# A change to a kernel

A Trainium2 kernel in raw Bass for eight cores. Each change is traced through the code before it is run; then its result is given, and at the end why.

## The inputs

From the reference program:

~~~python
kernel_name = 'mk_seq_postln_d1_jaxref_1024_f1c22a'
~~~

The reference program's inputs, by name, type and shape, before any split over the cores:

~~~text
L0_attn_src: float32 [2, 8192, 1024]
L0_attn_ln1_g: float32 [1024]
L0_attn_ln1_b: float32 [1024]
L0_attn_ln2_g: float32 [1024]
L0_attn_ln2_b: float32 [1024]
L0_attn_W1: float32 [1024, 4096]
L0_attn_b1: float32 [4096]
L0_attn_W2: float32 [4096, 1024]
L0_attn_b2: float32 [1024]
L0_ffn_Wg: float32 [8, 1024]
L0_ffn_bg: float32 [8]
L0_ffn_w1: float32 [8, 2048, 1024]
L0_ffn_w2: float32 [8, 1024, 1024]
~~~

## The kernel

This version passes the check below. Parts that the changes do not touch are left out, as marked.

~~~python
import numpy as np
import ml_dtypes
import concourse.bass as bass
import concourse.mybir as mybir
from concourse.bass_utils import run_bass_kernel_spmd
F32 = mybir.dt.float32
BF16 = mybir.dt.bfloat16
I32 = mybir.dt.int32
U32 = mybir.dt.uint32
AF = mybir.ActivationFunctionType
ALU = mybir.AluOpType
AX = mybir.AxisListType
NCORES = 8
T = 2048
HALO = 256
TH = T + 2 * HALO
D = 1024
DC = 8
H = 16
S = 8192
DFF = 4096
NHC = DFF // 128
NT = T // 128
NKT = TH // 128
NB = NT // 2
E = 8
MDFF = 2048
LN_EPS = 1e-5
CAP = 640
CT = CAP // 128
CH = CAP // 2
NSLOT = E * CAP
ROW = 1088
BIG = 4096.0
W_CT = 512
W_F = 520
W_S = 528
W_T = 536
PRE = (1, 4)
NOS = 5
SBUF_BASE = 16512
SBUF_END = 229376 - 64
class Ctr:
    def __init__(self, nc, name):
        self.h = nc.alloc_semaphore(name)
        self.n = 0
    def inc(self, instr, k=1):
        instr.then_inc(self.h, k)
        self.n += k
        return (self.h, self.n)
    def now(self):
        return (self.h, self.n)
class Bump:
    def __init__(self, lo, hi):
        self.at, self.hi = lo, hi
    def take(self, nbytes):
        o = (self.at + 31) // 32 * 32
        self.at = o + nbytes
        assert self.at <= self.hi, (self.at, self.hi)
        return o
class Builder:
# ... lines 62 to 64 left out
        self.te, self.ve, self.se, self.sy, self.ge = nc.tensor, nc.vector, nc.scalar, nc.sync, nc.gpsimd
# ... lines 66 to 75 left out
    def wait(self, eng, *toks):
        for tok in toks:
            if tok is None:
                continue
            h, n = tok
            key = (eng.engine, id(h))
            if self.seen.get(key, 0) >= n:
                continue
            self.seen[key] = n
            eng.wait_ge(h, n)
    def dram(self):
        nc = self.nc
        def ext(name, shape, dt=F32):
            return nc.dram_tensor(name, shape, dt, kind="ExternalInput").ap()
# ... lines 90 to 100 left out
        self.d_sut = ext("sut", [128, 128], BF16)
        self.d_vones = ext("vones", [128, NKT], BF16)
        self.d_misc = ext("misc", [128, 48])
        self.d_out = nc.dram_tensor("out", [T, D], F32, kind="ExternalOutput").ap()
        self.d_y = nc.dram_tensor("y_d", [T, D], F32, kind="Internal").ap()
        self.d_acc = nc.dram_tensor("acc_d", [T, D], F32, kind="Internal").ap()
        self.d_pw1 = nc.dram_tensor("pw1_d", [len(PRE), 128, DC, MDFF], BF16, kind="Internal").ap()
        self.d_pw2 = nc.dram_tensor("pw2_d", [len(PRE), 128, DC, D], BF16, kind="Internal").ap()
        self.d_xg = nc.dram_tensor("xg_d", [NSLOT, ROW // 2], I32, kind="Internal").ap()
    def sbuf(self):
        nc = self.nc
        def at(name, shape, dt, off):
            return nc.alloc_sbuf_tensor_at(name, shape, dt, offset=off).ap()
        cb = Bump(SBUF_BASE, SBUF_BASE + 4352)
        def con(name, shape, dt):
            n = int(np.prod(shape[1:])) * (2 if dt == BF16 else 4)
            return at(name, shape, dt, cb.take(n))
# ... lines 118 to 125 left out
        self.MISC = con("misc_s", [128, 48], F32)
        self.VONES = con("vones_s", [128, NKT], BF16)
        self.CTALL = con("ctall_s", [128, NT, E], F32)
        self.NEGM = con("negm_s", [128, 1], F32)
        self.MROW = con("mrow_s", [128, 1], F32)
# ... lines 131 to 162 left out
        RO = W2O + 65536
# ... lines 164 to 172 left out
        RA = nb.at
# ... lines 174 to 179 left out
        self.ES = at("es", [128, 4, 1280], BF16, x.take(4 * 2560))
        self.TMP = at("tmpa", [128, 2, 256], F32, x.take(2 * 1024))
        self.ONESF = at("onesf_s", [1, 128], F32, x.take(512))
        self.IDENTF = at("identf_s", [128, 128], F32, x.take(512))
# ... lines 184 to 192 left out
        self.SB = [at(f"sb{k}", [128, D], F32, b.take(4096)) for k in range(2)]
        assert u3 + 4096 + 2 * 2176 + 2048 <= sfo and b.at <= sfo + 4 * 4096
        b.at = sfo + 4 * 4096
        self.UT = at("ut", [128, DC, 256], BF16, b.take(4096))
# ... lines 197 to 223 left out
        self.PS = nc.alloc_psum_tensor("ps", [128, 8, 512], F32).ap()
        self.PSB = self.PS.bitcast(BF16)
    def sems(self):
        nc = self.nc
        self.sT, self.sV, self.sS, self.sP = (Ctr(nc, "s_" + x) for x in "tvsp")
        self.cC = Ctr(nc, "c_const")
        self.cI = Ctr(nc, "c_ident")
# ... lines 231 to 252 left out
    def preload_set(self, name):
        from concourse.hw_specs import get_activation_tables
        names = list(get_activation_tables(self.nc.m.arch).keys())
        self.se.add_instruction(mybir.InstLoadActFuncSet(
            name=self.nc.get_next_instruction_name(), act_func_set_id=names.index(name),
            ins=[], outs=[]))
    def stats(self, k, src):
        ve, sV = self.ve, self.sV
        ve.bn_stats(self.ST[k][:, 0:6], src[:, 0:512])
        self.wait(ve, sV.inc(ve.bn_stats(self.ST[k][:, 6:12], src[:, 512:1024])))
        self.wait(ve, sV.inc(ve.bn_aggr(self.MV[k], self.ST[k])))
        return sV.inc(ve.tensor_scalar_add(self.VE[k], self.MV[k][:, 1:2], LN_EPS))
    def rstd(self, k, v_ve):
        self.wait(self.ge, v_ve)
        return self.sP.inc(self.ge.tensor_tensor(self.RS[k], self.VE[k], self.MH, ALU.pow))
    def key_blocks(self, kts, hp, n, bank, col):
        mm = None
        for x, kt in enumerate(kts):
            for j in range(n):
                c = col + 128 * (n * x + j)
                mm = self.te.matmul(self.PSB[:, bank, c:c + 128], self.VTOK[:, kt % 7, hp + j, 1:129], self.IDENT,
                                    is_transpose=True, start=True, stop=True)
        return self.sT.inc(mm)
    def key_copy(self, eng, ctr, kts, hp, n, bank, col, *toks):
        self.wait(eng, *toks)
        k = len(kts)
        dst = self.SRCB[:, kts[0] % 7:kts[0] % 7 + k, hp:hp + n, :]
        src = self.PSB[:, bank, col:col + 128 * n * k].rearrange("p (k c n) -> p k c n", k=k, c=n)
        return ctr.inc(eng.tensor_copy(dst, src) if eng is self.ve else eng.copy(dst, src))
    def load_sf(self, kt, *free):
        sy = self.sy
        self.wait(sy, *free)
        self.sf_tok[kt] = self.cSF[kt % 7].inc(
            sy.dma_start(out=self.SF[:, kt % 7], in_=self.d_srcP[128 * kt:128 * kt + 128, :]), 16)
    def build_v(self, kt, *free):
        ge, sl = self.ge, kt % 7
        self.wait(ge, *free)
        self.wait(ge, self.sf_tok[kt], self.v_const)
        ge.tensor_copy(self.VTOK[:, sl, :, 0:130:129], self.VONES[:, kt:kt + 1].unsqueeze(1).broadcast_to([128, 8, 2]))
        self.vt_tok[kt] = self.sP.inc(ge.tensor_copy(
            self.VTOK[:, sl, :, 1:129], self.SF[:, kt % 7].rearrange("p (c n) -> p c n", c=8)))
    def load_w(self, i):
        if i < 8:
            r = self.d_w1.rearrange("(c p) n -> p c n", p=128)
            self.w1_tok = self.cW1.inc(self.ge.dma_start(out=self.W1[:, i, :], in_=r[:, i, :]), 16)
        else:
            j = 4 * (i - 8)
            r = self.d_w2.rearrange("(c p) n -> p c n", p=128)
            g = max(0, i - 13)
            self.w2_tok[g] = self.cW2[g].inc(self.ge.dma_start(out=self.W2[:, j:j + 4, :], in_=r[:, j:j + 4, :]), 16)
    def prologue(self):
        te, ve, se, sy, ge = self.te, self.ve, self.se, self.sy, self.ge
        self.k_tok, self.sf_tok, self.vt_tok, self.w2_tok = {}, {}, {}, {}
        rows = self.d_srcP[0:640, :].rearrange("(k p) n -> p k n", p=128)
        PARTS = ((0, 2), (2, 4), (4, 8))
        def load_part(x):
            lo, hi = (128 * h for h in PARTS[x])
            return self.cF[x].inc(sy.dma_start(out=self.SF[:, 0:5, lo:hi], in_=rows[:, :, lo:hi]), 16)
        d_f = [load_part(0)]
        v_ident = self.cI.inc(sy.dma_start(out=self.IDENT, in_=self.d_ident), 16)
        d_f.append(load_part(1))
        self.cC.inc(sy.dma_start(out=self.VONES, in_=self.d_vones), 16)
        self.v_const = self.cC.inc(sy.dma_start(out=self.TRI, in_=self.d_tri), 16)
        d_f.append(load_part(2))
        for kt in range(5):
            self.sf_tok[kt] = d_f[2]
        for kt in (5, 6):
            self.load_sf(kt)
        def cast(eng, ctr, x, k0, k1):
            h0, h1 = PARTS[x]
            self.wait(eng, d_f[x])
            return ctr.inc(eng.tensor_copy(
                self.VTOK[:, k0:k1, h0:h1, 1:129],
                self.SF[:, k0:k1, 128 * h0:128 * h1].rearrange("p k (c n) -> p k c n", n=128)))
        ve.memset(self.ONESF, 1.0)
        ve.memset(self.ONESB, 1.0)
        ve.memset(self.MH, -0.5)
        ve.memzero(self.CZ)
        ve.memset(self.CO, 1.0)
        v_a = cast(ve, self.sV, 0, 0, 3)
        p_a = cast(ge, self.sP, 0, 3, 5)
        self.wait(ve, v_ident)
        v_id = self.sV.inc(ve.tensor_copy(self.IDENTF, self.IDENT))
        self.preload_set("exp_and_others")
        p_b = cast(ge, self.sP, 1, 0, 5)
        self.wait(ge, self.v_const)
        p_one = self.sP.inc(ge.tensor_copy(self.VTOK[:, 0:5, :, 0:130:129],
                                           self.VONES[:, 0:5].unsqueeze(2).unsqueeze(3).broadcast_to([128, 5, 8, 2])))
        self.va_tok = (v_a, p_one)
        for kt in range(5):
            self.vt_tok[kt] = cast(ge, self.sP, 2, kt, kt + 1)
        for kt in (7, 8):
            self.load_sf(kt, v_a, self.vt_tok[kt - 7])
        self.build_v(5)
        self.wait(te, v_a, v_ident)
        t0 = self.key_blocks((0, 1, 2), 0, 2, 0, 0)
        self.wait(te, p_a)
        t1 = self.key_blocks((3, 4), 0, 2, 1, 0)
        k_a = (self.key_copy(se, self.sS, (0, 1, 2), 0, 2, 0, 0, t0), self.key_copy(ve, self.sV, (3, 4), 0, 2, 1, 0, t1))
        self.wait(te, *k_a)
        t = self.sT.inc(te.matmul(self.PS[:, 5, :], self.SRCB[0:64, 2, 0, :], self.SRCB[0:64, 0:4, 0, :],
                                  start=True, stop=True))
        self.wait(te, p_b)
        t0 = self.key_blocks((0, 1, 2), 2, 2, 6, 0)
        t1 = self.key_blocks((3, 4), 2, 2, 7, 0)
        self.wait(ve, t)
        v_m = self.sV.inc(ve.tensor_reduce(self.MROW, self.PS[:, 5, :], AX.X, ALU.max))
        self.k_b = (self.key_copy(se, self.sS, (0, 1, 2), 2, 2, 6, 0, t0),
                    self.key_copy(ve, self.sV, (3, 4), 2, 2, 7, 0, t1))
        def offset():
            self.wait(te, v_m, v_id)
            t = self.sT.inc(te.matmul(self.PS[0:1, 5, 0:128], self.MROW, self.IDENTF, is_transpose=True,
                                      start=True, stop=True))
            self.wait(ve, t)
            v = self.sV.inc(ve.tensor_reduce(self.MROW[0:1, :], self.PS[0:1, 5, 0:128], AX.X, ALU.max))
            self.wait(te, v)
            t = self.sT.inc(te.matmul(self.PS[:, 5, 0:1], self.ONESF, self.MROW[0:1, :], start=True, stop=True))
            self.wait(ve, t)
            return self.sV.inc(ve.tensor_scalar(self.NEGM, self.PS[:, 5, 0:1], -1.0, 24.0, ALU.mult, ALU.add))
        self.offset = offset
    def attention(self):
        te, ve, se, sy, ge = self.te, self.ve, self.se, self.sy, self.ge
        sT, sV, sS, sP = self.sT, self.sV, self.sS, self.sP
        PS, ES = self.PS, self.ES
        NU = NT * 8
        t_qk, t_pv, s_ex, v_mk, v_ev, t_kb = {}, {}, {}, {}, {}, {}
        self.wait(ve, self.v_const)
        tri = self.TRI.unsqueeze(1).broadcast_to([128, 2, 2, 128])
        def qk(n):
            i, hp = divmod(n, 8)
            b0 = 3 * (n % 2)
            if i == 0 and hp in (2, 4):
                self.wait(te, *(self.k_b if hp == 2 else self.k_c))
            if i > 0:
                self.wait(te, self.k_tok[i + 4, hp])
            if n >= 2:
                self.wait(te, s_ex[n - 2])
            mm = t_e4 = None
            for j, hf in ((4, 0), (1, 1), (0, 0), (2, 1), (1, 0), (3, 1), (2, 0), (4, 1), (3, 0), (0, 1)):
                col = 896 * hf + 128 * j
                if (j, hf) == (0, 1):
                    self.wait(te, t_e4)
                mm = te.matmul(PS[:, b0 + col // 512, col % 512:col % 512 + 128],
                               self.SRCB[64 * hf:64 * hf + 64, (i + j) % 7, hp, :],
                               self.SRCB[64 * hf:64 * hf + 64, (i + 2) % 7, hp, :],
                               start=True, stop=True)
                if t_e4 is None:
                    t_e4 = sT.inc(mm)
            t_qk[n] = sT.inc(mm)
        def ex(n):
            b0 = 3 * (n % 2)
            self.wait(se, t_qk[n])
            if n >= 4:
                self.wait(se, t_pv[n - 4])
            src = bass.AP(PS.tensor, PS.offset + 512 * b0, [[4096, 128], [896, 2], [1, 640]])
            s_ex[n] = sS.inc(se.activation(ES[:, n % 4, :].rearrange("p (h k) -> p h k", h=2), src, AF.Exp,
                                           bias=self.NEGM))
        def second_half(x):
            kts = ((0, 1), (2, 3), (4,))[x]
            self.wait(te, self.vt_tok[4], *(self.k_b if x == 0 else self.k_c))
            t = self.key_blocks(kts, 4, 4, 7, 0)
            self.k_c = (self.key_copy(ve, sV, kts, 4, 4, 7, 0, t),)
        def key_part(n):
            i, hp = divmod(n, 8)
            kt = i + 5
            if hp % 2 or kt >= NKT:
                return
            h0, nk = ((0, 0), (0, 3), (3, 3), (6, 2))[hp // 2] if i == 0 else (hp, 2)
            if nk:
                self.wait(te, self.vt_tok[kt])
                t_kb[group(n)] = h0, nk, self.key_blocks((kt,), h0, nk, 6 + group(n) % 2, 520)
        def mask(n):
            self.wait(ve, s_ex[n])
            e = bass.AP(ES.tensor, ES.offset + (n % 4) * 1280, [[5120, 128], [640, 2], [512, 2], [1, 128]])
            v_mk[n] = sV.inc(ve.tensor_mul(e, e, tri))
        def group(n):
            i, hp = divmod(n, 8)
            return 4 * i + hp // 2
        def pv(n):
            i, hp = divmod(n, 8)
            g = group(n)
            bank = 6 + g % 2
            if i == 0 and hp == 0:
                self.wait(te, *self.va_tok, *self.k_b)
            if i > 0 or hp == 4:
                self.wait(te, self.vt_tok[i + 4])
            if hp % 2 == 0 and g >= 2:
                self.wait(te, v_ev[g - 2])
            if g == 1:
                self.wait(te, *self.k_c)
            key_part(n)
            self.wait(te, v_mk[n])
            mm = None
            for hf in range(2):
                c0 = 130 * (hp % 2) + 65 * hf
                for j in range(5):
                    mm = te.matmul(PS[:, bank, c0:c0 + 65],
                                   ES[:, n % 4, 640 * hf + 128 * j:640 * hf + 128 * j + 128],
                                   self.VTOK[:, (i + j) % 7, hp, 65 * hf:65 * hf + 65],
                                   start=(j == 0), stop=(j == 4))
            t_pv[n] = sT.inc(mm)
        def load_consts():
            for out, in_ in ((self.SUT, self.d_sut), (self.B1T, self.d_b1T), (self.MISC, self.d_misc),
                             (self.WG, self.d_wgT.rearrange("(c p) e -> p c e", p=128)),
                             (self.BG, self.d_bg.broadcast_to([128, E]))):
                self.c2_tok = self.cG1.inc(sy.dma_start(out=out, in_=in_), 16)
            self.cG1.inc(sy.dma_start(out=self.G1, in_=self.d_rows[0:1, :].broadcast_to([128, D])), 16)
            self.g1_tok = self.cG1.inc(sy.dma_start(out=self.B1, in_=self.d_rows[1:2, :].broadcast_to([128, D])), 16)
        def evict(n):
            i, hp = divmod(n, 8)
            if hp % 2 == 0:
                return
            g = group(n)
            bank, k, nh = 6 + g % 2, g % 2, 4
            h0 = 2 * (hp - 1)
            self.wait(ve, t_pv[n])
            if g in t_kb:
                b0, nk, tok = t_kb[g]
                tok = self.key_copy(ve, sV, (i + 5,), b0, nk, bank, 520, tok)
                for h in range(b0, b0 + nk):
                    self.k_tok[i + 5, h] = tok
            base, pairs = PS.offset + 512 * bank, nh // 2
            sums = bass.AP(PS.tensor, base, [[4096, 128], [130, pairs], [129, 2]])
            vals = bass.AP(PS.tensor, base + 1, [[4096, 128], [130, pairs], [64, 2], [1, 64]])
            rd = self.RD[k][:, 0:nh].rearrange("p (c h) -> p c h", h=2)
            self.wait(ve, sV.inc(ve.reciprocal(rd, sums)))
            tmp = self.TMP[:, k, 0:64 * nh].rearrange("p (c h d) -> p c h d", h=2, d=64)
            v_ev[g] = sV.inc(ve.tensor_mul(tmp, vals, rd.unsqueeze(3).broadcast_to([128, pairs, 2, 64])))
            self.wait(ve, v_ev[g], self.sf_tok[i + 2], self.vt_tok[i + 2])
            y = self.SF[:, (i + 2) % 7, 64 * h0:64 * (h0 + nh)]
            v = sV.inc(ve.tensor_add(y, y, self.TMP[:, k, 0:64 * nh]))
            if hp == 7:
                self.wait(sy, v)
                self.ys_tok[i] = self.cYS[i % 3].inc(
                    sy.dma_start(out=self.d_y[128 * i:128 * i + 128, :], in_=self.SF[:, (i + 2) % 7]), 16)
                if i == 0:
                    load_consts()
                if i >= 1 and i + 8 < NKT:
                    self.load_sf(i + 8, self.ys_tok[i - 1])
                if i in (3, 4):
                    self.load_u(i - 3)
                if i == 13:
                    self.load_u(2, self.vt_tok[NKT - 1])
        self.ys_tok = {}
        self.u_tok, self.p_r1, self.v_u, self.s_ub, self.t_ut, self.s_ut = {}, {}, {}, {}, {}, {}
        self.x_bank3 = None
        prep = {}
        for t in (0, 1):
            for x, go in enumerate(self.prep_steps(t)):
                prep[NU - 44 + 16 * t + 3 * x] = go
        for n in range(NU + 3):
            if n in (2, 3, 4):
                second_half(n - 2)
            if n < NU:
                if n != 1:
                    qk(n)
                if n == 0:
                    v_negm = self.offset()
                    self.wait(te, v_negm)
                    self.wait(se, v_negm)
                    qk(1)
                ex(n)
            if 0 <= n - 1 < NU:
                mask(n - 1)
            if 0 <= n - 2 < NU:
                pv(n - 2)
            if 0 <= n - 3 < NU:
                evict(n - 3)
            if n in prep:
                prep[n]()
            if n % 8 == 2 and n < NU and n // 8 + 6 < NKT:
                i = n // 8
                self.build_v(i + 6, t_pv[8 * i - 1] if i >= 1 else None)
            if n % 8 == 3 and n // 8 < 14:
                self.load_w(n // 8)
            if n == NU - 10:
                self.prep_cast(0, ge, sP)
            if n == NU - 4:
                self.prep_cast(1, ge, sP, self.ys_tok[11])
            if n == NU:
                self.wait(te, s_ex[NU - 2])
                for t in (0, 1):
                    self.prep_ut(t, self.vt_tok[NKT - 1], bank=2 - t)
        self.t_attn = t_pv[NU - 1]
        self.s_attn = s_ex[NU - 1]
        self.v_attn = sV.now()
    def load_u(self, t, *free):
        sy = self.sy
        self.wait(sy, self.ys_tok[t], *free)
        self.u_tok[t] = self.cU[t % 4].inc(sy.dma_start(out=self.U[t % 4], in_=self.d_y[128 * t:128 * t + 128, :]), 16)
    def load_sb(self, t, *free):
        sy = self.sy
        self.wait(sy, *free)
        self.sbl_tok[t] = self.cSB[t % 2].inc(
            sy.dma_start(out=self.SB[t % 2], in_=self.d_srcP[HALO + 128 * t:HALO + 128 * t + 128, :]), 16)
    def add_sb(self, t):
        ve = self.ve
        self.wait(ve, self.sbl_tok[t], self.g2_tok)
        self.v_sba[t] = self.sV.inc(ve.tensor_add(self.SB[t % 2], self.SB[t % 2], self.B2L))
    def prep_steps(self, t):
        ve, sV = self.ve, self.sV
        k, u = t % 2, self.U[t % 4]
        def half(x):
            self.wait(ve, self.u_tok[t])
            self.v_bs = sV.inc(ve.bn_stats(self.ST[k][:, 6 * x:6 * x + 6], u[:, 512 * x:512 * x + 512]))
        def moments():
            self.wait(ve, self.v_bs)
            self.wait(ve, sV.inc(ve.bn_aggr(self.MV[k], self.ST[k])))
            self.p_r1[t] = self.rstd(k, sV.inc(ve.tensor_scalar_add(self.VE[k], self.MV[k][:, 1:2], LN_EPS)))
        def centre():
            self.wait(ve, self.g1_tok)
            self.v_c1 = sV.inc(ve.scalar_tensor_tensor(u, u, self.MV[k][:, 0:1], self.G1, ALU.subtract, ALU.mult))
        def scale():
            self.wait(ve, self.v_c1, self.p_r1[t])
            self.v_u[t] = sV.inc(ve.scalar_tensor_tensor(u, u, self.RS[k], self.B1, ALU.mult, ALU.add))
        return [lambda: half(0), lambda: half(1), moments, centre, scale]
    def prep(self, t):
        for go in self.prep_steps(t):
            go()
    def prep_cast(self, t, eng=None, ctr=None, *free):
        eng, ctr = eng or self.se, ctr or self.sS
        self.wait(eng, self.v_u[t], self.t_ut.get(t - 1), self.vt_tok[NKT - 1], *free)
        dst, src = self.UBF1 if t == 1 else self.UBF, self.U[t % 4]
        self.s_ub[t] = ctr.inc(eng.copy(dst, src) if eng is self.se else eng.tensor_copy(dst, src))
    def transpose8(self, src, *toks, bank=3):
        te = self.te
        self.wait(te, *toks)
        if bank == 3:
            self.wait(te, self.x_bank3)
        mm = None
        for dc in range(DC):
            mm = te.matmul(self.PSB[:, bank, 128 * dc:128 * dc + 128], src[:, 128 * dc:128 * dc + 128], self.IDENT,
                           is_transpose=True, start=True, stop=True)
        return self.sT.inc(mm)
    def prep_ut(self, t, *free, bank=3):
        se = self.se
        self.t_ut[t] = self.transpose8(self.UBF1 if t == 1 else self.UBF, self.s_ub[t], bank=bank)
        self.wait(se, self.t_ut[t], *free)
        c = 128 * (t % 2)
        self.s_ut[t] = self.sS.inc(
            se.copy(self.UT[:, :, c:c + 128], self.PSB[:, bank, :].rearrange("p (c n) -> p c n", c=DC)))
        if bank == 3:
            self.x_bank3 = self.s_ut[t]
    def post(self, t):
        ve, se, sy, sV = self.ve, self.se, self.sy, self.sV
        k, u = 2 + t % 2, self.U[t % 4]
        b = 4 + 2 * (t % 2)
        self.wait(ve, self.t_f2[t], self.s_ub[t])
        self.v_f2[t] = sV.inc(ve.tensor_add(u, u, self.PS[:, b:b + 2, :].rearrange("p b n -> p (b n)")))
        self.wait(ve, self.v_f2[t])
        p = self.rstd(k, self.stats(k, u))
        self.wait(ve, sV.inc(ve.scalar_tensor_tensor(u, u, self.MV[k][:, 0:1], self.G2, ALU.subtract, ALU.mult)))
        self.wait(ve, p, self.v_sba[t])
        self.v_sb[t] = sV.inc(ve.scalar_tensor_tensor(u, u, self.RS[k], self.SB[t % 2], ALU.mult, ALU.add))
        self.wait(ve, self.v_sb[t])
        p = self.rstd(k, self.stats(k, u))
        self.wait(ve, p)
        self.v_x1[t] = sV.inc(ve.tensor_scalar(u, u, self.MV[k][:, 0:1], self.RS[k], ALU.subtract, ALU.mult))
        self.wait(sy, self.v_x1[t])
        self.ac_tok[t] = self.cAC[t % 4].inc(sy.dma_start(out=self.d_acc[128 * t:128 * t + 128, :], in_=u), 16)
        if t + 2 < NT:
            self.load_sb(t + 2, self.v_sb[t])
    def hi_cast(self, t):
        se = self.se
        self.wait(se, self.v_x1[t], self.sc_tok.get(t - 2), self.xi_tok if t % 2 else None)
        self.s_hi[t] = self.sS.inc(se.copy(self.HI[t % 2][:, 0:D], self.U[t % 4]))
    def low(self, t):
        ve = self.ve
        self.wait(ve, self.s_hi[t], self.t_lo.get(t - 1))
        self.v_lo[t] = self.sV.inc(ve.tensor_sub(self.LO, self.U[t % 4], self.HI[t % 2][:, 0:D]))
    def gate_hi(self, t):
        se = self.se
        tok = self.transpose8(self.HI[t % 2], self.s_hi[t])
        self.wait(se, tok, self.t_glo.get(t - 1))
        self.x_bank3 = self.s_ht[t] = self.sS.inc(
            se.copy(self.HT, self.PSB[:, 3, :].rearrange("p (c n) -> p c n", c=DC)))
    def gate_lo(self, t):
        te, se = self.te, self.se
        self.wait(te, self.s_ht[t], self.v_cum.get(t - 1))
        mm = None
        for dc in range(DC):
            mm = te.matmul(self.PS[:, 2, 0:16], self.HT[:, dc, :], self.WGC[:, dc, :], start=(dc == 0), stop=False)
        t_h = self.sT.inc(mm)
        self.t_lo[t] = tok = self.transpose8(self.LO, self.v_lo[t])
        self.wait(se, tok, t_h)
        self.x_bank3 = self.s_lt[t] = self.sS.inc(
            se.copy(self.HT, self.PSB[:, 3, :].rearrange("p (c n) -> p c n", c=DC)))
    def gate_mm(self, t):
        te, ve, se, sV = self.te, self.ve, self.se, self.sV
        g, PS = self.G, self.PS
        self.wait(te, self.s_lt[t])
        mm = None
        for dc in range(DC):
            mm = te.matmul(PS[:, 2, 0:8], self.HT[:, dc, :], self.WGC[:, dc, 0:8], start=False, stop=(dc == DC - 1))
        self.t_glo[t] = self.sT.inc(mm)
        w = lambda ins: self.wait(ve, sV.inc(ins))
        iota = self.MISC[:, 0:16].rearrange("p (a e) -> p a e", a=2)
        self.wait(ve, self.t_glo[t])
        w(ve.tensor_add(g["l1"], PS[:, 2, 8:16], self.BG))
        w(ve.tensor_add(g["lg"], PS[:, 2, 0:8], g["l1"]))
        w(ve.max(g["srt"], g["lg"]))
        sV.inc(ve.tensor_sub(g["df"], g["srt"][:, 1:2], g["srt"][:, 0:1]))
        v_df = sV.now()
        self.wait(se, v_df)
        s_ex = self.sS.inc(se.activation(g["ex"], g["df"], AF.Exp))
        w(ve.max_index(g["ix"], g["srt"], g["lg"]))
        w(ve.tensor_copy(g["ixf"], g["ix"][:, 0:2]))
        w(ve.tensor_tensor(g["oh"], iota, g["ixf"].unsqueeze(2).broadcast_to([128, 2, E]), ALU.is_equal))
        v_ind = sV.inc(ve.tensor_add(g["ind"], g["oh"][:, 0, :], g["oh"][:, 1, :]))
        sV.inc(ve.tensor_tensor(g["mm"][:, 0:1], g["ixf"][:, 0:1], g["ixf"][:, 1:2], ALU.min))
        w(ve.tensor_tensor(g["mm"][:, 1:2], g["ixf"][:, 0:1], g["ixf"][:, 1:2], ALU.max))
        w(ve.tensor_tensor(g["ohm"], iota, g["mm"].unsqueeze(2).broadcast_to([128, 2, E]), ALU.is_equal))
        hii = self.HII[t % 2]
        hif = hii.bitcast(F32)
        self.wait(ve, self.sc_tok.get(t - 2), self.xi_tok if t % 2 else self.v_hi0)
        sV.inc(ve.tensor_scalar(hii[:, W_F:W_F + 16].rearrange("p (a e) -> p a e", a=2), g["ohm"],
                                self.MISC[:, 32 + t:33 + t], BIG, ALU.mult, ALU.add))
        sV.inc(ve.tensor_scalar(hii[:, W_T:W_T + 1], self.MISC[:, 32 + t:33 + t], BIG, None, ALU.add))
        self.wait(ve, s_ex)
        w(ve.tensor_scalar_add(g["df"], g["ex"], 1.0))
        w(ve.reciprocal(g["w"][:, 0:1], g["df"]))
        w(ve.tensor_mul(g["w"][:, 1:2], g["ex"], g["w"][:, 0:1]))
        w(ve.tensor_mul(g["ow"], g["oh"], g["w"].unsqueeze(2).broadcast_to([128, 2, E])))
        w(ve.tensor_add(self.CTALL[:, t, :], g["ow"][:, 0, :], g["ow"][:, 1, :]))
        sV.inc(ve.tensor_copy(hif[:, W_CT:W_CT + 8], self.CTALL[:, t, :]))
        self.v_ind[t] = v_ind
    def gate_cnt(self, t):
        te, ve, ge, sV = self.te, self.ve, self.ge, self.sV
        g, PS = self.G, self.PS
        hii = self.HII[t % 2]
        w = lambda ins: self.wait(ve, sV.inc(ins))
        self.wait(te, self.v_ind[t])
        te.matmul(PS[:, 2, 16:24], self.SUT, g["ind"], start=True, stop=True)
        t_c = self.sT.inc(te.matmul(PS[:, 2, 24:32], self.ONESB, g["ind"], start=False, stop=True,
                                    skip_group_check=True))
        self.wait(ve, t_c)
        w(ve.tensor_add(g["sl"], PS[:, 2, 16:24], self.BASEC))
        self.v_cum[t] = sV.inc(ve.tensor_add(self.BASEC, PS[:, 2, 24:32], self.BASEC))
        w(ve.tensor_mul(g["so"], g["oh"], g["sl"].unsqueeze(1).broadcast_to([128, 2, E])))
        w(ve.tensor_reduce(g["sf"], g["so"], AX.X, ALU.add))
        v_si = sV.inc(ve.tensor_copy(self.SI[t % 2], g["sf"]))
        self.wait(ge, v_si, self.s_hi[t], self.xi_tok)
        for a in range(2):
            self.sc_tok[t] = self.cSC[t % 2].inc(ge.indirect_dma_start(
                out=self.d_xg, out_offset=bass.IndirectOffsetOnAxis(ap=self.SI[t % 2][:, a:a + 1], axis=0),
                in_=hii, in_offset=None, bounds_check=self.r_slot, oob_is_err=False), 16)
    def ffn(self):
        te, ve, se, sy, ge = self.te, self.ve, self.se, self.sy, self.ge
        sT, sV, sS = self.sT, self.sV, self.sS
        self.sbl_tok, self.v_sba, self.t_f2 = {}, {}, {}
        self.v_f2, self.v_sb, self.v_x1, self.ac_tok, self.s_hi, self.v_lo = {}, {}, {}, {}, {}, {}
        self.t_lo, self.s_ht, self.s_lt, self.t_glo, self.v_ind, self.v_cum, self.sc_tok = {}, {}, {}, {}, {}, {}, {}
        self.x_bank3 = self.s_attn
        after_a = (self.t_attn, self.s_attn, self.v_attn)
        last_ys = tuple(self.ys_tok[i] for i in range(NT - 3, NT))
        self.wait(se, self.t_attn, self.c2_tok)
        self.wait(ge, *after_a)
        for e in (ve, sy):
            self.wait(e, *after_a)
        self.load_w(14)
        self.load_w(15)
        self.cB2.inc(sy.dma_start(out=self.B2F, in_=self.d_rows[4:5, :].broadcast_to([3, D])), 16)
        for e in (ve, sy):
            self.wait(e, *last_ys)
        self.load_sb(0)
        for o, r in ((self.G2, 2), (self.B2L, 3)):
            self.g2_tok = self.cG2.inc(sy.dma_start(out=o, in_=self.d_rows[r:r + 1, :].broadcast_to([128, D])), 16)
        self.load_sb(1)
        sV.inc(ve.memset(self.HII[0], 0))
        self.v_hi0 = sV.now()
        sV.inc(ve.memset(self.HII[1][:, 0:W_F], 0))
        v_in = sV.inc(ve.memset(self.HII[1][:, W_F:ROW // 2], int(BIG)))
        self.wait(ve, self.c2_tok)
        ve.tensor_copy(self.BASEC, self.MISC[:, 24:32])
        self.wait(ve, sV.inc(ve.tensor_copy(self.WGC[:, :, 0:E], self.WG)))
        sV.inc(ve.scalar_tensor_tensor(self.WGC[:, :, E:2 * E], self.WGC[:, :, 0:E], -1.0, self.WG,
                                       ALU.mult, ALU.add))
        lo = self.LO[0:3, :]
        self.wait(ve, self.cB2.now())
        for k in range(3):
            self.wait(ve, sV.inc(ve.tensor_copy(lo, self.B2F)))
            m = self.MISC[0:3, 16 + k:17 + k]
            if k == 0:
                sV.inc(ve.tensor_scalar(self.B2R, lo, m, None, ALU.mult))
            else:
                sV.inc(ve.scalar_tensor_tensor(self.B2R, lo, m, self.B2R, ALU.mult, ALU.add))
            self.wait(ve, sV.inc(ve.tensor_sub(self.B2F, self.B2F, lo)))
        v_b2 = sV.now()
        self.load_u(3, v_b2)
        def clear_lists():
            self.wait(se, v_in)
            self.xi_tok = self.cXI.inc(se.dma_start(
                out=self.d_xg.rearrange("(t p) c -> p t c", p=128),
                in_=self.HII[1].unsqueeze(1).broadcast_to([128, NSLOT // 128, ROW // 2])), 16)
        self.wait(te, self.w1_tok)
        precast = self.precast_list()
        s_h = {}
        for b in range(NB):
            ta, tb = 2 * b, 2 * b + 1
            pa, pb = ta - 2, tb - 2
            na, nb = ta + 2, tb + 2
            more = b + 1 < NB
            self.wait(te, self.s_ut[ta], self.s_ut[tb])
            for hc in range(NHC):
                n = b * NHC + hc
                bank = n % 2
                if n >= 2:
                    self.wait(te, s_h[n - 2])
                mm = None
                for dc in range(DC):
                    mm = te.matmul(self.PS[:, bank, 0:256], self.W1[:, dc, 128 * hc:128 * hc + 128], self.UT[:, dc, :],
                                   start=(dc == 0), stop=(dc == DC - 1))
                t1 = sT.inc(mm)
                self.wait(se, t1)
                s_h[n] = sS.inc(se.activation(self.HQ[:, hc, :], self.PS[:, bank, 0:256], AF.Relu,
                                              bias=self.B1T[:, hc:hc + 1]))
                self.t_f1end = t1
                if b == 0 and hc == 26:
                    clear_lists()
                if b > 0:
                    if hc == 0:
                        self.post(pb)
                    if hc == 1:
                        self.gate_hi(pa)
                    if hc == 4:
                        self.gate_lo(pa)
                    if hc == 10:
                        self.gate_mm(pa)
                    if hc == 12:
                        self.hi_cast(pb)
                    if hc == 14:
                        self.gate_cnt(pa)
                        self.low(pb)
                    if hc == 15:
                        self.gate_hi(pb)
                    if hc == 18:
                        self.gate_lo(pb)
                    if hc == 21:
                        self.gate_mm(pb)
                    if hc == 25:
                        self.gate_cnt(pb)
                    if hc == 28:
                        self.add_sb(ta)
                        self.add_sb(tb)
                    if hc == 26:
                        for go in precast[2 * b - 2:2 * b]:
                            go()
                    if more and hc == 2:
                        self.load_u(na, self.ac_tok[pa], self.s_hi[pa], self.v_lo[pa])
                    if more and hc == 15:
                        self.load_u(nb, self.ac_tok[pb], self.s_hi[pb], self.v_lo[pb])
                if more and hc == 22:
                    self.prep(na)
            self.wait(te, self.w2_tok[0], v_b2, self.v_attn)
            if not more:
                self.early_expert_loads()
            for k, t in enumerate((ta, tb)):
                if t >= 2:
                    self.wait(te, self.v_f2[t - 2])
                if k == 1:
                    if b == 0:
                        self.add_sb(0)
# ... lines 815 to 820 left out
                for hc in range(NHC):
                    self.wait(te, s_h[b * NHC + hc], self.w2_tok[max(0, hc // 4 - 5)])
                    for hf in range(2):
                        mm = te.matmul(self.PS[:, 4 + 2 * k + hf, :], self.HQ[:, hc, 128 * k:128 * k + 128],
                                       self.W2[:, hc, 512 * hf:512 * hf + 512], start=False, stop=(hc == NHC - 1))
                    if more and k == 0:
                        if hc == 2:
                            self.prep_cast(na)
# ... lines 829 to 835 left out
                    if k == 1:
                        if hc == 22:
                            self.hi_cast(ta)
                            self.low(ta)
                        if not more and hc == 25:
                            self.gate_hi(ta)
                        if not more and hc == 28:
                            self.gate_lo(ta)
                self.t_f2[t] = sT.inc(mm)
        ta, tb = NT - 2, NT - 1
        self.post(tb)
        self.gate_mm(ta)
# ... lines 848 to 853 left out
        self.gate_cnt(tb)
        self.t_f2end = self.t_f2[NT - 1]
    def early_expert_loads(self):
        self.e1_tok, self.e2_tok = {}, {}
        for go in self.load_w1e(0, self.t_f1end):
            go()
    def precast_list(self):
        ge = self.ge
        def part(x, w, lo, hi):
            def go():
                src, dst = ((self.d_mw1, self.d_pw1), (self.d_mw2, self.d_pw2))[w]
                self.pw_tok[x] = self.cPW[x].inc(ge.dma_start(
                    out=dst[x][:, lo:hi, :],
                    in_=src[PRE[x]].rearrange("(c p) n -> p c n", p=128)[:, lo:hi, :]), 16)
            return go
# ... lines 869 to 875 left out
        te, ve, se, sy, ge = self.te, self.ve, self.se, self.sy, self.ge
        sV = self.sV
# ... lines 878 to 898 left out
        def part(c):
            def go():
                self.wait(self.ge, *free)
                self.e1_tok[e] = self.cD1[e % 2].inc(self.ge.dma_start(
                    out=self.W1E[e % 2][:, c:c + 2, :],
                    in_=self.d_mw1[e].rearrange("(c p) n -> p c n", p=128)[:, c:c + 2, :]), 16)
            return go
        return [part(c) for c in (0, 2, 4, 6)]
    def load_w2e(self, e, *free):
        if e in PRE:
            self.wait(self.sy, self.pw_tok[PRE.index(e)], *free)
            self.e2_tok[e] = self.cE2[e % 2].inc(
                self.sy.dma_start(out=self.W2E[e % 2], in_=self.d_pw2[PRE.index(e)]), 16)
            return
        self.wait(self.ge, *free)
        self.e2_tok[e] = self.cD2[e % 2].inc(self.ge.dma_start(
            out=self.W2E[e % 2], in_=self.d_mw2[e].rearrange("(c p) n -> p c n", p=128)), 16)
    def sparse(self):
        te, ve, se, sy, ge = self.te, self.ve, self.se, self.sy, self.ge
        sT, sV, sS, sP = self.sT, self.sV, self.sS, self.sP
        PS, PSB = self.PS, self.PSB
        xg_tok, ga_tok, gs_tok, os_tok = {}, {}, {}, {}
        t_xt, s_xt, t_w1, t_w2, v_y, v_o = {}, {}, {}, {}, {}, {}
        end_b = (self.t_f2end, self.v_cum[NT - 1], self.s_lt[NT - 1], self.sc_tok[NT - 1], self.sc_tok[NT - 2],
                 *(self.ac_tok[t] for t in range(NT - 4, NT)))
        def load_xg(e, *free):
            self.wait(sy, *free)
            xg_tok[e] = self.cXG[e % 2].inc(sy.dma_start(
                out=self.XGI[e % 2],
                in_=self.d_xg[CAP * e:CAP * e + CAP, :].rearrange("(t p) c -> p t c", p=128)), 16)
# ... lines 929 to 941 left out
        def transposes(e, t):
# ... lines 943 to 946 left out
            self.wait(te, xg_tok[e], *ring_b[r])
            if e == 0 and t == 0:
                self.wait(te, *end_b)
            if t == 0 and e >= 2:
                self.wait(te, t_w1[e - 2])
            mm = None
# ... lines 953 to 956 left out
            xt, src = self.XT[e % 2][:, :, 128 * t:128 * t + 128], PSB[:, bank, :].rearrange("p (c n) -> p c n", c=DC)
            if e == 0 and t % 2:
                self.wait(ve, t_xt[e, t])
                s_xt[e, t] = sV.inc(ve.tensor_copy(xt, src))
# ... lines 961 to 969 left out
        for e in range(E):
            k = e % 2
            for t in range(CT):
# ... lines 973 to 977 left out
                if gi >= 8:
                    self.wait(ge, gs_tok[gi - 8], v_o.get(gi - 8))
                ga_tok[gi] = self.cGA[sl].inc(ge.indirect_dma_start(
                    out=self.GA[sl], out_offset=None, in_=self.d_acc,
                    in_offset=bass.IndirectOffsetOnAxis(ap=self.XGI[k][:, t, W_T:W_T + 1], axis=0),
                    bounds_check=self.r_tok, oob_is_err=False), 16)
            if e >= 1 and e + 1 < E and e + 1 not in PRE:
                self.load_w2e(e + 1, t_w2[e - 1, CT - 1])
            self.wait(te, self.e1_tok[e], *(s_xt[e, t] for t in range(CT)))
            for j in range(DC):
# ... lines 988 to 1011 left out
                self.wait(ve, s_sg[n], tu)
                if j == 0 and e >= 1:
                    self.wait(ve, t_w2[e - 1, CT - 1])
                v_a[n] = sV.inc(ve.tensor_mul(self.AB[:, j, :].rearrange("p (x n) -> p x n", x=2),
# ... lines 1016 to 1021 left out
            for t in range(CT):
# ... lines 1023 to 1039 left out
                v_y[gi] = sV.inc(ve.scalar_tensor_tensor(
                    ga, PS[:, ba:ba + 2, :].rearrange("p b n -> p (b n)"), self.XGF[k][:, t, W_CT + e:W_CT + e + 1], ga,
                    ALU.mult, ALU.add))
                ring_a[ra] = [v_y[gi]]
                self.wait(ve, v_y[gi])
# ... lines 1045 to 1049 left out
                if e > 0:
                    q = gi % 4
                    p_r = self.rstd(q, self.stats(q, ga))
                    def finish(gi=gi, sl=sl, q=q, p_r=p_r, k=k, t=t, e=e):
                        o = gi % NOS
                        self.wait(ve, p_r, os_tok.get(gi - NOS))
                        v_o[gi] = sV.inc(ve.tensor_scalar(self.OS[o], self.GA[sl], self.MV[q][:, 0:1], self.RS[q],
                                                          ALU.subtract, ALU.mult))
                        self.wait(ge, v_o[gi])
                        os_tok[gi] = self.cOS[o].inc(ge.indirect_dma_start(
                            out=self.d_out, out_offset=bass.IndirectOffsetOnAxis(ap=self.XGI[k][:, t, W_S + e:W_S + e + 1], axis=0),
                            in_=self.OS[o], in_offset=None, bounds_check=self.r_tok, oob_is_err=False), 16)
# ... lines 1062 to 1068 left out
            if e + 2 < E:
                if e + 2 in PRE:
                    self.load_w2e(e + 2, t_w2[e, CT - 1])
                load_xg(e + 2, t_xt[e, CT - 1], v_y[CT * e + CT - 1],
                        *(gs_tok[CT * e + t] for t in range(CT)), *(os_tok.get(CT * e + t) for t in range(CT)))
        for c in self.cOS:
            self.wait(ge, c.now())
        for c in self.cGS:
            self.wait(ge, c.now())
    def dense(self):
        nc = self.nc
        te, ve, se, sy, ge = self.te, self.ve, self.se, self.sy, self.ge
        fT, fV, fS, fP = (Ctr(nc, "f_" + x) for x in "tvsp")
        fD, fO = Ctr(nc, "f_d"), Ctr(nc, "f_o")
        PS, PSB = self.PS, self.PSB
        end_b = (self.t_f1end, self.t_f2end, self.v_cum[NT - 1], self.s_lt[NT - 1],
                 *(self.sc_tok[t] for t in (NT - 2, NT - 1)),
                 *(self.ac_tok[t] for t in range(NT - 4, NT)))
        for eng in (te, ve, se, sy, ge):
            self.wait(eng, *end_b)
# ... lines 1089 to 1091 left out
        for c in range(4):
# ... lines 1093 to 1109 left out
            for e in range(E):
# ... lines 1111 to 1131 left out
                for t in range(4):
# ... lines 1133 to 1142 left out
                    v_end = fV.inc(ve.scalar_tensor_tensor(
                        y, PS[:, 2:4, :].rearrange("p b n -> p (b n)"), self.CTALL[:, 4 * c + t, e:e + 1], y,
                        ALU.mult, ALU.add))
                    self.wait(ve, v_end)
            for t in range(4):
# ... lines 1148 to 1158 left out
_NC_CACHE = {}
def get_nc():
    if "nc" not in _NC_CACHE:
        _NC_CACHE["nc"] = Builder().nc
    return _NC_CACHE["nc"]
def make_inputs(core, X):
# ... lines 1165 to 1170 left out
    inside = (np.arange(TH) + t0 - HALO >= 0) & (np.arange(TH) + t0 - HALO < S)
    vones = inside.reshape(NKT, 128).T.astype(np.float32).astype(bf)
    k = np.arange(128)[:, None]
    q = np.arange(128)[None, :]
    tri = np.stack([(k >= q), (k <= q)], axis=1).astype(np.float32).astype(bf)
    misc = np.zeros((128, 48), np.float32)
    misc[:, 0:16] = np.tile(np.arange(8), 2)[None, :]
# ... lines 1178 to 1198 left out
def kernel(**inputs):
    nc = get_nc()
    in_maps = [make_inputs(c, inputs) for c in range(NCORES)]
    res = run_bass_kernel_spmd(nc, in_maps, core_ids=list(range(NCORES)))
    out = np.empty((2, S, D), np.float32)
    for c in range(NCORES):
        b, t0 = c // 4, 2048 * (c % 4)
        out[b, t0:t0 + T] = np.asarray(res.results[c]["out"])
    return out
~~~

## The check

Each version is built for the chip and then run in the instruction-level simulator with its race detector on. The run must end, and the outputs must be finite and agree with the reference within bounds. A version can fail by a data race, a semaphore race, a deadlock, NaN or inf, wrong values, a read of memory that it has not written, or a refusal by the build. The simulator fills memory that was never written with NaN and refuses most reads of bytes that still belong to an earlier tile.

## Change 1, to the kernel above

~~~diff
--- before.py
+++ after.py
@@ -375,7 +375,7 @@
         sT, sV, sS, sP = self.sT, self.sV, self.sS, self.sP
         PS, ES = self.PS, self.ES
         NU = NT * 8
-        t_qk, t_pv, s_ex, v_mk, v_ev, t_kb = {}, {}, {}, {}, {}, {}
+        t_qk, t_pv, s_ex, v_mk, v_ev, t_kb, p_ad = {}, {}, {}, {}, {}, {}, {}
         self.wait(ve, self.v_const)
         tri = self.TRI.unsqueeze(1).broadcast_to([128, 2, 2, 128])
         def qk(n):
@@ -476,11 +476,12 @@
             vals = bass.AP(PS.tensor, base + 1, [[4096, 128], [130, pairs], [64, 2], [1, 64]])
             rd = self.RD[k][:, 0:nh].rearrange("p (c h) -> p c h", h=2)
             self.wait(ve, sV.inc(ve.reciprocal(rd, sums)))
+            self.wait(ve, p_ad.get(g - 2))
             tmp = self.TMP[:, k, 0:64 * nh].rearrange("p (c h d) -> p c h d", h=2, d=64)
             v_ev[g] = sV.inc(ve.tensor_mul(tmp, vals, rd.unsqueeze(3).broadcast_to([128, pairs, 2, 64])))
-            self.wait(ve, v_ev[g], self.sf_tok[i + 2], self.vt_tok[i + 2])
             y = self.SF[:, (i + 2) % 7, 64 * h0:64 * (h0 + nh)]
-            v = sV.inc(ve.tensor_add(y, y, self.TMP[:, k, 0:64 * nh]))
+            self.wait(ge, v_ev[g], self.sf_tok[i + 2])
+            v = p_ad[g] = sP.inc(ge.tensor_tensor(y, y, self.TMP[:, k, 0:64 * nh], ALU.add))
             if hp == 7:
                 self.wait(sy, v)
                 self.ys_tok[i] = self.cYS[i % 3].inc(
@@ -500,7 +501,7 @@
         for t in (0, 1):
             for x, go in enumerate(self.prep_steps(t)):
                 prep[NU - 44 + 16 * t + 3 * x] = go
-        for n in range(NU + 3):
+        for n in range(NU + 4):
             if n in (2, 3, 4):
                 second_half(n - 2)
             if n < NU:
@@ -514,16 +515,16 @@
                 ex(n)
             if 0 <= n - 1 < NU:
                 mask(n - 1)
-            if 0 <= n - 2 < NU:
-                pv(n - 2)
             if 0 <= n - 3 < NU:
-                evict(n - 3)
+                pv(n - 3)
+            if 0 <= n - 4 < NU:
+                evict(n - 4)
             if n in prep:
                 prep[n]()
-            if n % 8 == 2 and n < NU and n // 8 + 6 < NKT:
+            if n % 8 == 3 and n < NU and n // 8 + 6 < NKT:
                 i = n // 8
                 self.build_v(i + 6, t_pv[8 * i - 1] if i >= 1 else None)
-            if n % 8 == 3 and n // 8 < 14:
+            if n % 8 == 4 and n // 8 < 14:
                 self.load_w(n // 8)
             if n == NU - 10:
                 self.prep_cast(0, ge, sP)
~~~

### Trace

1. The hunks in order:
- A new dict `p_ad`.
- In `evict`: VE waits on `p_ad.get(g - 2)` before writing `TMP[:, k]`. The VE wait on `sf_tok`/`vt_tok` is removed. The residual add into `SF[:, (i+2)%7]` moves from VE/`sV` to Pool/`sP`, after a Pool wait on `v_ev[g]` and `sf_tok[i+2]`.
- The loop grows to `range(NU + 4)`, trips 0..131.
- `pv` runs at lag 3 and `evict` at lag 4.
- `build_v` moves to trips with n%8==3, `load_w` to n%8==4.

2. ES slots at the new lag. `ex(n)` writes slot n%4 after `self.wait(se, t_pv[n - 4])`. At trip 4 that needs `t_pv[0]`, and `pv(0)` ran at trip 3. At trip 60, `pv(56)` ran at trip 59. At trip 127, `pv(123)` ran at trip 126. The token always exists, and four slots suffice. `mask(n-1)` precedes `pv(n-3)`, so `v_mk` exists as well.

3. Keys for the next block. Does `k_tok[i+4, hp]` exist when `qk(8i+hp)` asks for it? For block 0, heads 0..2 are copied at `evict(3)`, now trip 7, and `qk(8)` comes at trip 8. Heads 3..5 come at `evict(5)`, trip 9, and are needed from trip 11. Heads 6 and 7 come at `evict(7)`, trip 11, and are needed at trip 14. For later blocks, `evict(8(i-1)+hp+1)` runs at trip 8i+hp-3, for even hp. No key is missing.

4. PSUM banks 6 and 7. `pv(2g)` runs at trip 2g+3 and waits on `v_ev[g-2]`, set by `evict(2g-3)` at trip 2g+1. VE completes in order, so that token also covers the earlier `key_copy` and reciprocal reads. `second_half` still uses bank 7 at trips 2..4. `pv(2)`, the first use of bank 7 by `pv`, is now trip 5 and waits on `k_c`. Pool reads only SBUF here, so no PSUM operand reaches it.

5. `build_v(i+6)` at trip 8i+3 waits on `t_pv[8i-1]`. `pv(8i-1)` ran at trip 8i+2, so the move matches the lag. Its first reader, `key_part` for kt=i+6, is at trip 8i+11. The last build, kt=19, is at trip 107; `load_u(2, self.vt_tok[NKT - 1])` runs in `evict(111)` at trip 115. `sf_tok[19]` is set in `evict(95)`, trip 99. All in time.

6. Deadlock: every new wait names a token whose instruction was emitted earlier. VE waits on `p_ad[g-2]`; that add waits on `v_ev[g-2]`, earlier in VE's stream. Consistent with emission order, so no cycle.

7. The new Pool operand: `ge.tensor_tensor(y, y, TMP..., ALU.add)` has fp32 SBUF inputs and output over 128 partitions, the kind of operation `rstd` already issues on Pool. Legal, and the arithmetic is unchanged.

8. The removed `vt_tok[i+2]` wait. Could the add overwrite SF before a cast has read it? For kt=2, columns 0:256 were read by VE under `v_a`; `v_ev[0]` is a later count on the same `sV`. Columns 256:512 were read under `p_b`, on which TensorE waited before `key_blocks`; that order reaches Pool through `t_pv` and `v_ev`. Columns 512:1024 belong to `vt_tok[kt]`, covered by `pv(4)` waiting on `vt_tok[4]`. From i=1, `pv` waits on `vt_tok[i+4]`, a later `sP` count. The lost wait is replaced transitively.

9. TMP inside the loop: `TMP[:, g%2]` is read by the add of g-2 and rewritten by the multiply of g, which first waits on `p_ad.get(g - 2)`. The store to `d_y` waits on `v`, now the `sP` token of the block's fourth add, which also counts the earlier three. `load_sf(i+8)` waits on `ys_tok[i-1]`. SF and TMP are ordered throughout the loop.

10. The tail. `evict(127)` at trip 131 issues `v_ev[63]` on VE and then `p_ad[63]` on Pool. Afterwards `self.v_attn = sV.now()` is `v_ev[63]`, the multiply. Before the change that count was the add itself. So `v_attn` no longer says that TMP has been read. Who relies on it?

11. In `ffn`, `after_a = (self.t_attn, self.s_attn, self.v_attn)`. SyncE is covered: at i=15, `self.wait(sy, v)` already waits on `p_ad[63]`. VE is covered before its memsets by `last_ys`, whose `ys_tok[15]` store followed that add. TensorE's later wait on `v_attn` protects PSUM, which Pool does not touch. SE writes `HQ` after `t_attn` alone, so the passing placement could not have relied on `v_attn` there.

12. Pool remains: `self.wait(ge, *after_a)`, then `self.load_w(14)` and `self.load_w(15)`, DMAs into `W2[:, 24:28]` and `W2[:, 28:32]`. Pool has no wait on `p_ad[62]` or `p_ad[63]` before them. Does emission on the Pool queue suffice? The Trainium skill, in its GPSIMD reference, states that completion gates whatever waits on the instruction's semaphore and does not hold back the next Pool instruction. SWDGE descriptors come from a pair of Q7 cores. For the detector the DMA therefore has no completion order after the add.

13. Does that DMA write TMP? The placement lines in `sbuf` are left out in part. What is printed: W2 is 65536 bytes per partition, with `RO = W2O + 65536`. Loads 8..13 fill its first 49152 bytes during attention; the last 16384 bytes are held back until `after_a`. The separate allocator `x` takes ES 10240, TMP 2048, ONESF 512 and IDENTF 512, 13312 in all, which fits that tail. If `x` starts there, TMP is at bytes 10240..12287 of the tail, inside `load_w(15)`. SRCB or VTOK could also fit, so the overlap is strongly suggested, not shown.

14. The remaining places: `load_w` at n%8==4 issues loads 0..13 at trips 4..108, one trip later than before. `prep_ut` at n==128 uses banks 2 and 1 after `s_ex[126]`, and qk(127) uses banks 3..5. `prep_cast(1, ...)` at trip 124 waits on `ys_tok[11]`, from trip 99. These close.

15. Weighing: the pipeline shift and the in-loop handoff close with explicit tokens. The one fault candidate is the final Pool add reading TMP while the Pool-issued W2 tail load writes over it, since `v_attn` now ends at the multiply. If the tail overlays TMP as the sizes suggest, two accesses to SBUF lack an order and the detector should report them. Otherwise the version passes. The forecast is a data race, with real doubt because the placement is unseen.

Verdict before the run: it fails with a data race (chance of passing: 42 in 100).

### Result

The version failed with a data race.

~~~text
RaceCondition: Single-core race (core 0)
WRITE(w2_s_102) without proper synchronization with prior op READ(tmpa_110) which is Pool instruction #123, but this WRITE is only synchronized with Pool instructions through #122. The current op is SDMA packets on SWDGE queue 0 (qPoolDynamic) engines 0,1,2,3,4,5,6,7,8,9,10,11,12,13,14,15 (#15 on engine 0).
Prior Instruction I-4530 :  PL TensorTensor out=[dt.float32@sf_108_set+3584:[[7168, 128], [1, 256]]] in=[dt.float32@sf_108_set+3584:[[7168, 128], [1, 256]], dt.float32@tmpa_110_set:[[512, 128], [1, 256]]] op=AluOpType.add  update:S[s_p]++1
Current Instruction I-4560 :  PL DMACopy out=[dt.bfloat16@w2_s_102_set+28672:[[32768, 128], [1024, 4], [1, 1024]]] in=[dt.float32@w2_set+3670016:[[1024, 128], [131072, 4], [1, 1024]]] queue=qPoolDynamic mode=Copy oob_is_err=True cce_op=AluOpType.bypass single_packet=False ant_dge_precooked=False  update:S[c_w22]+=16
~~~

## Trying a fix

Steps 10 to 13 found this fault. The read of tmpa_110 is Pool #123, add 62 by its operands; the write to w2_s_102 at +28672 is `load_w(15)`, ordered only through #122. A repair can give Pool the last add's `sP` count in `after_a`, covering add 63 too.

~~~diff
--- before.py
+++ after.py
@@ -538,4 +538,5 @@
         self.s_attn = s_ex[NU - 1]
         self.v_attn = sV.now()
+        self.p_attn = sP.now()
     def load_u(self, t, *free):
         sy = self.sy
@@ -705,5 +706,5 @@
         self.t_lo, self.s_ht, self.s_lt, self.t_glo, self.v_ind, self.v_cum, self.sc_tok = {}, {}, {}, {}, {}, {}, {}
         self.x_bank3 = self.s_attn
-        after_a = (self.t_attn, self.s_attn, self.v_attn)
+        after_a = (self.t_attn, self.s_attn, self.v_attn, self.p_attn)
         last_ys = tuple(self.ys_tok[i] for i in range(NT - 3, NT))
         self.wait(se, self.t_attn, self.c2_tok)
~~~

At the end of `attention`, `sP.now()` names the add of group 63, so the Pool wait before `load_w(14)` and `load_w(15)` covers both last reads of `TMP`. That add waits only on earlier work, so no cycle appears. The remaining risk is a later write over `SF` or `TMP` from an engine that still lacks this order, behind a left-out placement. The printed waits of VE and SyncE make that unlikely. Chance of passing: 88 in 100.

The patched version passed the check.

The run confirms the order that Pool lacked; the patched version was not run on a chip. The patch cures the fault and keeps the pipeline shift. It gives up any overlap of the last adds with `load_w(14)` and `load_w(15)`. The entry in `after_a` reaches VE and SyncE too, but `last_ys` holds VE there anyway and SyncE has already waited on that count. No other printed place needs mending.

## Why change 1 failed

The deciding rule is that for the detector Pool's program order alone does not put the DMA after the adds' reads of `TMP`; in line with it, the Trainium skill's GPSIMD page says that completion gates whatever waits on the instruction's semaphore and does not hold back the next Pool instruction. Before the change the add ran on VE, and its count was `v_attn`, so `self.wait(ge, *after_a)` covered it. Whether data breaks on a chip is not run.

The trace in hindsight. The cause reached is the real one. Steps 10 and 12 decided it, and both hold. Step 13 rested on the left-out placement and guessed that `x` begins at the W2 tail; the message settles that `TMP` overlaps `load_w(15)`, though not the exact start. Of the two adds that step 12 listed, the message names one. The trace named no second fault, and the pass of the patched version, which keeps the pipeline shift, agrees with steps 2 to 9 in the simulator only.

To carry over. When the last reader of a buffer moves to another engine, check that every phase-end token built from the old engine's counter still covers that read. This includes DMAs issued from the new engine's own queue, because Pool program order is not completion.
